# A change to a kernel

A Trainium2 kernel in raw Bass. Each change is traced through the code before it is run; then its result is given, and at the end why.

## The inputs

From the reference program:

~~~python
kernel_name = 'mk_flamingo_gated_d1_seqx_r8_bae4a1'
~~~

The reference program's inputs, by name, type and shape:

~~~text
x: float32 [8, 128, 256]
ctx_2048: float32 [8, 128, 256]
g_xattn: float32 [1]
g_ffn: float32 [1]
L0_xattn_ssm_kernel: float32 [16, 256]
L0_xattn_D: float32 [16]
L0_ffn_w_gate: float32 [1024, 256]
L0_ffn_w_up: float32 [1024, 256]
L0_ffn_w_down: float32 [256, 1024]
~~~

## The kernel

This version passes the check below.

~~~python
from contextlib import ExitStack
import concourse.bass as bass
from concourse import mybir
ALU = mybir.AluOpType
ACT = mybir.ActivationFunctionType
F32 = mybir.dt.float32
BF16 = mybir.dt.bfloat16
AX_X = mybir.AxisListType.X
LN_EPS = 1e-5
Q_EPS = 1e-5
ROUND = 12582912.0
P = 128
HD = 8
HB = HD // 2
PAIRS = 3 * HB * HB
GH = 4
def gated_block(nc, x, ctx_in, g_xattn, g_ffn, filt, D, w_gate, w_up, w_down, out):
    B, S, L = x.shape
    H = filt.shape[0]
    F = w_gate.shape[0]
    NH = 2
    BH = B // NH
    NP = B // 2
    LB = L // P
    KT = L // P
    FT = F // P
    NG = H // GH
    ROWS = LB * BH
    SLOTS = HD
    ACC = SLOTS // 4
    FW = 512
    NF = F // FW
    assert S == P and L == 2 * P and B == 8 and H * HD == P and F == 2 * FW
    with ExitStack() as ctx:
        def sb(name, shape, dt=F32):
            return ctx.enter_context(nc.sbuf_tensor(name, shape, dt))
        def ps(name, shape):
            return ctx.enter_context(nc.psum_tensor(name, shape, F32))
        def sem(name):
            return ctx.enter_context(nc.semaphore(name))
        x_sb = sb("x_sb", [P, B, L])
        ident = sb("ident", [P, P])
        flip = sb("flip", [P, P])
        identb = sb("identb", [P, P], BF16)
        skip = sb("skip", [H, 1])
        toep = sb("toep", [P, H, L])
        kT = sb("kT", [P, NH, NG, ROWS, GH, HD])
        qT = sb("qT", [P, NH, ROWS, H, HD])
        kk = sb("kk", [P, NH, NG, ROWS, GH, PAIRS])
        prod = sb("prod", [P, NH, SLOTS, ROWS, P])
        late = prod[:, 1].rearrange("p s r n -> p (s r n)")
        WN = F * L // P
        xn = late[:, WN:2 * WN].rearrange("p (b l) -> p b l", b=B)
        ctx_sb = sb("ctx_sb", [P, B, L])
        wint = [kT[:, 0].rearrange("p g r h i -> p (g r h i)").bitcast(BF16), sb("wint1", [P, WN], BF16)[:],
                sb("wint2", [P, WN], BF16)[:]]
        wgT = sb("wgT", [P, KT, F], BF16)
        wuT = sb("wuT", [P, KT, F], BF16)
        wdT = sb("wdT", [P, FT, L], BF16)
        x1 = ctx_sb
        ones = sb("ones", [P, P])
        free = kk[:, 0].rearrange("p g r h c -> p (g r h c)")
        ln2 = free[:, 0:B * L].rearrange("p (b l) -> p b l", b=B)
        xq = free[:, B * L:B * L * 3 // 2].bitcast(BF16).rearrange("p (b l) -> p b l", b=B)
        xqT = free[:, B * L * 3 // 2:2 * B * L].bitcast(BF16).rearrange("p (b k t) -> p b k t", b=B, k=KT)
        sig = sb("sig", [P, 2, FW])
        ffn = sb("ffn", [P, 2 * WN])
        hid = [ffn[:, 0:F], ffn[:, F:2 * F], free[:, 2 * B * L:2 * B * L + F], free[:, 2 * B * L + F:2 * B * L + 2 * F]]
        hq = ffn[:, 2 * F:3 * F].bitcast(BF16).rearrange("p (n f) -> p n f", n=2)
        hqT = ffn[:, 3 * F:4 * F].bitcast(BF16).rearrange("p (n f t) -> p n f t", n=2, t=P)
        wraw = [late[:, 0:WN], ffn[:, 0:WN], ffn[:, WN:2 * WN]]
        sigf = sig[:].rearrange("p n c -> p (n c)")
        filt_sb = sigf[0:H, 0:L]
        taps = sigf[0:H, L:2 * L + P]
        junk = sigf.bitcast(BF16)
        y_sb = x_sb
        gains = sb("gains", [P, 2])
        tg = sb("tg", [P, 2])
        warm = sb("warm", [P, 1])
        stats = sb("stats", [P, B, 6])
        mv = sb("mv", [P, B, 2])
        rstd = sb("rstd", [P, B])
        veps = sb("veps", [P, B])
        neghalf = sb("neghalf", [P, B])
        stats2 = sb("stats2", [P, B, 6])
        mv2 = sb("mv2", [P, B, 2])
        rstd2 = sb("rstd2", [P, B])
        veps2 = sb("veps2", [P, B])
        wabs = sb("wabs", [P, 3])
        wscale = sb("wscale", [P, 3])
        winv = sb("winv", [P, 3])
        dscale = sb("dscale", [P, 1])
        roundc = sb("roundc", [P, 1])
        unround = sb("unround", [P, 1])
        amax = sb("amax", [P, B])
        xs = sb("xs", [P, B])
        xinv = sb("xinv", [P, B])
        xrec = sb("xrec", [P, B])
        gs = sb("gs", [P, B])
        us = sb("us", [P, B])
        hm = sb("hm", [P, B])
        hs = sb("hs", [P, B])
        xam = sb("xam", [P, B])
        hrec = sb("hrec", [P, B])
        hinv = sb("hinv", [P, B])
        os_ = sb("os_", [P, B])
        taps_dram = nc.dram_tensor("taps_dram", (H, P + L), F32, kind="Internal").ap()
        conv = ps("conv", [P, 3, 512])
        gate = ps("gate", [P, 512])
        up = ps("up", [P, 2, 512])
        tr = ps("tr", [P, 512])
        acc = ps("acc", [P, 512])
        early = [gate[:], up[:, 0, :], up[:, 1, :], acc[:]]
        trb = tr[:].bitcast(BF16)
        turned = [b.bitcast(BF16) for b in early[0:3]]
        s_ctx = [sem(f"ctx_loaded{i}") for i in range(NH)]
        s_x = [sem(f"x_loaded{i}") for i in range(NH)]
        s_taps = sem("taps_loaded")
        s_skip = sem("skip_loaded")
        s_tapsz = sem("taps_cleared")
        s_tapsd = sem("taps_added")
        s_tapsw = sem("taps_written")
        s_toep = [sem(f"toep_loaded{i}") for i in range(NG)]
        s_g = sem("gains_loaded")
        s_w = [sem(f"w_loaded{i}") for i in range(3)]
        s_const = sem("constants_set")
        s_ident = sem("ident_set")
        s_tg = sem("tanh_done")
        s_st = sem("ln1_stats")
        s_mv = sem("ln1_meanvar")
        s_rs = sem("ln1_rstd")
        s_vp = sem("ln1_veps")
        s_xn = sem("ln1_done")
        s_early = sem("early_transposed")
        s_earlyc = sem("early_copied")
        s_kk0 = sem("first_pairs_formed")
        s_kk = sem("pairs_formed")
        s_conv = sem("head_convolved")
        s_prod = sem("head_products")
        s_add1 = sem("addends_halved_once")
        s_add = sem("addends_halved")
        s_wabs = sem("w_abs_summed")
        s_wsum = sem("w_abs_total")
        s_wsc = sem("w_scales")
        s_dsc = sem("down_scale")
        s_wround = sem("w_rounded")
        s_wT = sem("w_turned")
        s_wTc = sem("w_turned_copied")
        s_wint = sem("w_integers")
        s_mix = sem("pair_mixed")
        s_x1 = sem("residual_done")
        s_mv2 = sem("ln2_meanvar")
        s_ln2 = sem("x_scale_chain")
        s_gs = sem("gate_scale_done")
        s_vp2 = sem("ln2_veps")
        s_rs2 = sem("ln2_rstd")
        s_xq = sem("x_quantised")
        s_xqp = sem("xq_transposed")
        s_xqT = sem("xq_copied")
        s_gate = sem("gate_done")
        s_up = sem("up_done")
        s_sig = sem("sigmoid_done")
        s_hid = sem("hidden_done")
        s_hch = sem("hidden_scale_chain")
        s_os = sem("out_scale_done")
        s_hr = sem("hidden_rounded")
        s_hq = sem("hidden_quantised")
        s_hp = sem("hidden_transposed")
        s_hT = sem("hidden_copied")
        s_y = sem("ffn_done")
        s_fin = sem("final_done")
        s_out = sem("out_stored")
        block = ctx.enter_context(nc.Block())
        WSUM_AT = {0: 3, 1: 7, 2: 10}
        TURN_W_AT = {0: 0, 1: 1, 2: 2}
        MIX_AT = 3
        QX_AT = 5
        XQ_AT = 7
        GU_AT = {0: 8, 1: 10, 2: 12, 3: 14}
        DOWN_AT = {0: 12, 1: 14}
        @block.sync
        def _(sp):
            def load_half(dst, src, s, done):
                sp.dma_start(dst[:, s * BH:(s + 1) * BH, :],
                             src[s * BH:(s + 1) * BH].rearrange("b p l -> p b l")).then_inc(done, 16)
            sp.dma_start(filt_sb, filt).then_inc(s_taps, 16)
            load_half(ctx_sb, ctx_in, 0, s_ctx[0])
            load_half(x_sb, x, 0, s_x[0])
            sp.wait_ge(s_tapsd, 2)
            sp.dma_start(taps_dram, taps).then_inc(s_tapsw, 16)
            load_half(ctx_sb, ctx_in, 1, s_ctx[1])
            sp.wait_ge(s_tapsw, 16)
            for g in range(NG):
                sp.dma_start(toep[:, g * GH:(g + 1) * GH], bass.AP(
                    taps_dram.tensor, g * GH * (P + L), [[1, P], [P + L, GH], [1, L]])).then_inc(s_toep[g], 16)
                if g == 0:
                    load_half(x_sb, x, 1, s_x[1])
            for i, w in enumerate((w_gate, w_up, w_down)):
                sp.dma_start(wraw[i].rearrange("p (t d) -> p t d", d=w.shape[1]),
                             w.rearrange("(t p) d -> p t d", p=P)).then_inc(s_w[i], 16)
            for t in range(B):
                sp.wait_ge(s_fin, t + 1)
                sp.dma_start(out[t], y_sb[:, t, :]).then_inc(s_out, 16)
            sp.wait_ge(s_out, 16 * B)
        def hidden_bank(t):
            return (tr[:] if t < BH or t % 2 == 0 else conv[:, 0, :]).bitcast(BF16)
        def out_bank(t):
            return (acc[:] if t < BH or t % 2 == 0 else conv[:, 1, :])[:, 0:L]
        def mix_bank(p):
            return (acc[:], tr[:], conv[:, 0, :], conv[:, 1, :])[p]
        def form_pairs(eng, s, g):
            kg = kT[:, s, g].rearrange("p r h i -> p (r h) i")
            og = kk[:, s, g].rearrange("p r h c -> p (r h) c")
            n = ROWS * GH
            for blk, i0, j0 in ((0, 0, 0), (1, HB, HB), (2, 0, HB)):
                o = og[:, :, blk * HB * HB:(blk + 1) * HB * HB].rearrange("p n (i j) -> p n i j", i=HB)
                a = kg[:, :, i0:i0 + HB].unsqueeze(3).to_broadcast([P, n, HB, HB])
                b = kg[:, :, j0:j0 + HB].unsqueeze(2).to_broadcast([P, n, HB, HB])
                last = eng.tensor_tensor(o, a, b, ALU.mult)
            return last
        @block.gpsimd
        def _(pool):
            pool.dma_start(skip[:], D.unsqueeze(1)).then_inc(s_skip, 16)
            pool.dma_start(gains[:, 0:1], g_xattn.unsqueeze(0).to_broadcast([P, 1])).then_inc(s_g, 16)
            pool.dma_start(gains[:, 1:2], g_ffn.unsqueeze(0).to_broadcast([P, 1])).then_inc(s_g, 16)
            nc.gpsimd.memset(ident[:], 0.0).then_inc(s_const, 1)
            nc.gpsimd.memset(identb[:], 0.0).then_inc(s_const, 1)
            nc.gpsimd.memset(flip[:], 0.0).then_inc(s_const, 1)
            pool.wait_ge(s_const, 3)
            nc.gpsimd.affine_select(out=ident[:], in_=ident[:], compare_op=ALU.not_equal, fill=1.0,
                                    base=0, pattern=[[-1, P]], channel_multiplier=1).then_inc(s_ident, 1)
            nc.gpsimd.affine_select(out=identb[:], in_=identb[:], compare_op=ALU.not_equal, fill=1.0,
                                    base=0, pattern=[[-1, P]], channel_multiplier=1).then_inc(s_ident, 1)
            nc.gpsimd.affine_select(out=flip[:], in_=flip[:], compare_op=ALU.not_equal, fill=1.0,
                                    base=1 - P, pattern=[[1, P]], channel_multiplier=1).then_inc(s_ident, 1)
            nc.gpsimd.memset(neghalf[:], -0.5).then_inc(s_const, 1)
            nc.gpsimd.memset(ones[:], 1.0).then_inc(s_const, 1)
            pool.wait_ge(s_const, 5)
            def rstd_of_half(s):
                pool.wait_ge(s_vp, s + 1)
                half = slice(s * BH, (s + 1) * BH)
                nc.gpsimd.tensor_tensor(rstd[:, half], veps[:, half], neghalf[:, half], ALU.pow).then_inc(s_rs, 1)
            def pairs(s, g):
                form_pairs(nc.gpsimd, s, g).then_inc(s_kk, 1)
            halved = [0]
            def halve(s, h0, n=GH):
                pool.wait_ge(s_prod, s * H + h0 + n)
                c = slice(h0 * HD, (h0 + n) * HD)
                lo = prod[:, s, 0:4, :, c].rearrange("p s r (h a j) -> p (s r) h a j", a=2, j=HB)
                hi = prod[:, s, 4:8, :, c].rearrange("p s r (h a j) -> p (s r) h a j", a=2, j=HB)
                for a in range(2):
                    nc.gpsimd.tensor_tensor(lo[:, :, :, a], lo[:, :, :, a], hi[:, :, :, 1 - a], ALU.add).then_inc(s_add1, 1)
                halved[0] += 1
                pool.wait_ge(s_add1, 2 * halved[0])
                nc.gpsimd.tensor_tensor(prod[:, s, 0:2, :, c], prod[:, s, 0:2, :, c], prod[:, s, 2:4, :, c],
                                        ALU.add).then_inc(s_add, 1)
            def rstd_of(n, b0, nb):
                pool.wait_ge(s_vp2, n + 1)
                nc.gpsimd.tensor_tensor(rstd2[:, b0:b0 + nb], veps2[:, b0:b0 + nb], neghalf[:, 0:nb],
                                        ALU.pow).then_inc(s_rs2, 1)
            def integers(t):
                pool.wait_ge(s_hr, t + 1)
                if t >= 2:
                    pool.wait_ge(s_hp, t - 1)
                nc.gpsimd.tensor_scalar(hq[:, t % 2, :], hid[t % 4], -ROUND, 1.0, ALU.add,
                                        ALU.mult).then_inc(s_hq, 1)
            rstd_of_half(0)
            pool.wait_ge(s_earlyc, 2)
            pairs(0, 1)
            pairs(0, 2)
            rstd_of_half(1)
            pairs(0, 3)
            pool.wait_ge(s_earlyc, 4)
            pairs(1, 0)
            halve(0, 0)
            pairs(1, 1)
            halve(0, 4)
            halve(0, 8)
            halve(0, 12, 2)
            halve(0, 14, 2)
            pairs(1, 2)
            rstd_of(0, 0, 4)
            halve(1, 0)
            pairs(1, 3)
            halve(1, 4)
            integers(0)
            integers(1)
            halve(1, 8)
            integers(2)
            halve(1, 12, 2)
            halve(1, 14, 2)
            integers(3)
            rstd_of(1, 4, 2)
            rstd_of(2, 6, 2)
            for t in range(BH, B):
                integers(t)
        @block.scalar
        def _(act):
            def copy_k(n, s, lb):
                act.wait_ge(s_early, n + 1)
                nc.scalar.copy(kT[:, s, :, lb * BH:(lb + 1) * BH].rearrange("p g b h i -> p b g (h i)"),
                               early[n % 4].rearrange("p (b g c) -> p b g c", b=BH, g=NG)).then_inc(s_earlyc, 1)
            def copy_q(n, s, lb):
                act.wait_ge(s_early, n + 1)
                nc.scalar.copy(qT[:, s, lb * BH:(lb + 1) * BH].rearrange("p b h i -> p (b h i)"),
                               early[n % 4]).then_inc(s_earlyc, 1)
            def sum_abs(i):
                act.wait_ge(s_w[i], 16)
                if i:
                    act.wait_ge(s_wabs, i)
                else:
                    act.wait_ge(s_tapsw, 16)
                nc.scalar.activation(junk, wraw[i], ACT.Abs, accum_out=wabs[:, i:i + 1]).then_inc(s_wabs, 1)
            def round_weight(i):
                act.wait_ge(s_wsc, 2 * (i + 1))
                nc.scalar.activation(wraw[i], wraw[i], ACT.Identity, bias=roundc[:],
                                     scale=winv[:, i:i + 1]).then_inc(s_wround, 1)
            def sign_weight(i):
                act.wait_ge(s_wround, i + 1)
                if i == 0:
                    act.wait_ge(s_kk, NG - 1)
                nc.scalar.activation(wint[i], wraw[i], ACT.Sign, bias=unround[:]).then_inc(s_wint, 1)
            def copy_weight(i):
                for c in range(2):
                    n = 2 * i + c
                    act.wait_ge(s_wT, n + 1)
                    dst = (wgT, wuT)[i][:, c, :] if i < 2 else \
                        wdT[:, c * 4:(c + 1) * 4, :].rearrange("p f o -> p (f o)")
                    nc.scalar.copy(dst, turned[n % 3]).then_inc(s_wTc, 1)
            act.wait_ge(s_tapsz, 3)
            nc.scalar.activation(warm[:], roundc[:], ACT.Sigmoid)
            for lb in range(LB):
                copy_k(lb, 0, lb)
            for lb in range(LB):
                copy_k(2 + lb, 1, lb)
            act.wait_ge(s_g, 32)
            nc.scalar.activation(tg[:], gains[:], ACT.Tanh).then_inc(s_tg, 1)
            act.wait_ge(s_tapsz, 3)
            for lb in range(LB):
                copy_q(4 + lb, 0, lb)
            sum_abs(0)
            for lb in range(LB):
                copy_q(6 + lb, 1, lb)
            sum_abs(1)
            round_weight(0)
            sign_weight(0)
            sum_abs(2)
            round_weight(1)
            sign_weight(1)
            round_weight(2)
            sign_weight(2)
            for i in range(3):
                copy_weight(i)
            def copy_xq(n, b0, nb):
                act.wait_ge(s_xqp, n + 1)
                nc.scalar.copy(xqT[:, b0:b0 + nb].rearrange("p b k t -> p (b k t)"), trb[:, 0:nb * L]).then_inc(s_xqT, 1)
            def sigmoid(t):
                for f in range(NF):
                    n = NF * t + f
                    act.wait_ge(s_gate, n + 1)
                    if n >= 2:
                        act.wait_ge(s_hid, n - 1)
                    nc.scalar.activation(sig[:, n % 2, :], gate[:], ACT.Sigmoid,
                                         scale=gs[:, t:t + 1]).then_inc(s_sig, 1)
            def round_hidden(t):
                act.wait_ge(s_hch, 4 * (t + 1))
                nc.scalar.activation(hid[t % 4], hid[t % 4], ACT.Identity, bias=roundc[:],
                                     scale=hinv[:, t:t + 1]).then_inc(s_hr, 1)
            def copy_hidden(t):
                act.wait_ge(s_hp, t + 1)
                if t >= 2:
                    act.wait_ge(s_y, t - 1)
                nc.scalar.copy(hqT[:, t % 2].rearrange("p f t -> p (f t)"), hidden_bank(t)).then_inc(s_hT, 1)
            act.wait_ge(s_wabs, 3)
            act.wait_ge(s_gs, 1)
            copy_xq(0, 0, 4)
            sigmoid(0)
            round_hidden(0)
            sigmoid(1)
            round_hidden(1)
            copy_hidden(0)
            sigmoid(2)
            copy_hidden(1)
            round_hidden(2)
            sigmoid(3)
            copy_hidden(2)
            round_hidden(3)
            copy_hidden(3)
            copy_xq(1, 4, 2)
            act.wait_ge(s_gs, 2)
            sigmoid(4)
            round_hidden(4)
            copy_xq(2, 6, 2)
            sigmoid(5)
            round_hidden(5)
            act.wait_ge(s_gs, 3)
            copy_hidden(4)
            sigmoid(6)
            copy_hidden(5)
            round_hidden(6)
            sigmoid(7)
            copy_hidden(6)
            round_hidden(7)
            copy_hidden(7)
        @block.vector
        def _(dve):
            nc.vector.memset(taps, 0.0).then_inc(s_tapsz, 1)
            nc.vector.memset(roundc[:], ROUND).then_inc(s_tapsz, 1)
            nc.vector.memset(unround[:], -ROUND).then_inc(s_tapsz, 1)
            dve.wait_ge(s_taps, 16)
            dve.wait_ge(s_skip, 16)
            dve.wait_ge(s_tapsz, 3)
            nc.vector.tensor_copy(taps[:, 0:L], filt_sb[:, ::-1]).then_inc(s_tapsd, 1)
            dve.wait_ge(s_tapsd, 1)
            nc.vector.tensor_tensor(taps[:, L - 1:L], taps[:, L - 1:L], skip[:], ALU.add).then_inc(s_tapsd, 1)
            def ln_stats(s):
                half = slice(s * BH, (s + 1) * BH)
                dve.wait_ge(s_x[s], 16)
                for b in range(s * BH, (s + 1) * BH):
                    nc.vector.bn_stats(stats[:, b], x_sb[:, b]).then_inc(s_st, 1)
                dve.wait_ge(s_st, (s + 1) * BH)
                for b in range(s * BH, (s + 1) * BH):
                    nc.vector.bn_aggr(mv[:, b], stats[:, b]).then_inc(s_mv, 1)
                dve.wait_ge(s_mv, (s + 1) * BH)
                nc.vector.tensor_scalar(veps[:, half], mv[:, half, 1], LN_EPS, None, ALU.add).then_inc(s_vp, 1)
            def ln_apply(s):
                dve.wait_ge(s_rs, s + 1)
                for b in range(s * BH, (s + 1) * BH):
                    nc.vector.tensor_scalar(xn[:, b].rearrange("p (a l) -> p a l", a=LB)[:, :, ::-1],
                                            x_sb[:, b].rearrange("p (a l) -> p a l", a=LB), mv[:, b, 0:1],
                                            rstd[:, b:b + 1], ALU.subtract, ALU.mult).then_inc(s_xn, 1)
            ln_stats(0)
            dve.wait_ge(s_earlyc, 2)
            form_pairs(nc.vector, 0, 0).then_inc(s_kk0, 1)
            ln_apply(0)
            ln_stats(1)
            def products(s, h):
                n = s * H + h
                dve.wait_ge(s_conv, n + 1)
                z = conv[:, n % 3, 0:ROWS * PAIRS].rearrange("p (r c) -> p r c", r=ROWS)
                zac = z[:, :, 0:2 * HB * HB].rearrange("p r (i j) -> p r i j", i=HD)
                zb = z[:, :, 2 * HB * HB:PAIRS].rearrange("p r (i j) -> p r i j", i=HB)
                q = qT[:, s, :, h]
                pr = prod[:, s, :, :, h * HD:(h + 1) * HD].rearrange("p s r j -> p r s j")
                nc.vector.tensor_tensor(pr[:, :, :, 0:HB], q.unsqueeze(3).to_broadcast([P, ROWS, HD, HB]),
                                        zac, ALU.mult)
                nc.vector.tensor_tensor(pr[:, :, 0:HB, HB:HD], q[:, :, 0:HB].unsqueeze(3).to_broadcast([P, ROWS, HB, HB]),
                                        zb, ALU.mult)
                nc.vector.tensor_tensor(pr[:, :, HB:HD, HB:HD], q[:, :, HB:HD].unsqueeze(3).to_broadcast([P, ROWS, HB, HB]),
                                        zb.rearrange("p r i j -> p r j i"), ALU.mult).then_inc(s_prod, 1)
            def weight_scale(i):
                dve.wait_ge(s_wsum, i + 1)
                c = slice(i, i + 1)
                nc.vector.tensor_scalar(wscale[:, c], tr[:, c], 1.0 / (F * L), Q_EPS, ALU.mult, ALU.add).then_inc(s_wsc, 1)
                dve.wait_ge(s_wsc, 2 * i + 1)
                nc.vector.reciprocal(winv[:, c], wscale[:, c]).then_inc(s_wsc, 1)
            dve.wait_ge(s_earlyc, 6)
            for h in range(H):
                if h == 1:
                    ln_apply(1)
                for i in range(3):
                    if h == WSUM_AT[i] + 2:
                        weight_scale(i)
                products(0, h)
            dve.wait_ge(s_tg, 1)
            nc.vector.tensor_tensor(dscale[:], wscale[:, 2:3], tg[:, 1:2], ALU.mult).then_inc(s_dsc, 1)
            dve.wait_ge(s_wint, 1)
            def residual(p):
                dve.wait_ge(s_mix, p + 1)
                two = slice(2 * p, 2 * p + 2)
                nc.vector.scalar_tensor_tensor(
                    out=x1[:, two].rearrange("p b l -> p (b l)"), in0=mix_bank(p), scalar=tg[:, 0:1],
                    in1=x_sb[:, two].rearrange("p b l -> p (b l)"), op0=ALU.mult, op1=ALU.add).then_inc(s_x1, 1)
                dve.wait_ge(s_x1, p + 1)
                for b in (2 * p, 2 * p + 1):
                    nc.vector.bn_stats(stats2[:, b], x1[:, b]).then_inc(s_mv2, 1)
            def mean_var(b0, nb):
                dve.wait_ge(s_mv2, 2 * b0 + nb)
                for b in range(b0, b0 + nb):
                    nc.vector.bn_aggr(mv2[:, b], stats2[:, b]).then_inc(s_mv2, 1)
                dve.wait_ge(s_mv2, 2 * (b0 + nb))
                nc.vector.tensor_scalar(veps2[:, b0:b0 + nb], mv2[:, b0:b0 + nb, 1], LN_EPS, None, ALU.add).then_inc(s_vp2, 1)
            ln2_steps = [0]
            def quantise_x(n, b0, nb):
                bs = slice(b0, b0 + nb)
                def step(ins, wait=True):
                    ins.then_inc(s_ln2, 1)
                    ln2_steps[0] += 1
                    if wait:
                        dve.wait_ge(s_ln2, ln2_steps[0])
                for b in range(b0, b0 + nb):
                    step(nc.vector.tensor_scalar(ln2[:, b], x1[:, b], mv2[:, b, 0:1], None, ALU.subtract), b == b0 + nb - 1)
                step(nc.vector.tensor_reduce(amax[:, bs], ln2[:, bs], AX_X, ALU.max, apply_absolute_value=True))
                dve.wait_ge(s_rs2, n + 1)
                step(nc.vector.tensor_tensor(xam[:, bs], amax[:, bs], rstd2[:, bs], ALU.mult))
                step(nc.vector.tensor_scalar(xs[:, bs], xam[:, bs], Q_EPS, 1.0 / 127, ALU.max, ALU.mult))
                step(nc.vector.reciprocal(xrec[:, bs], xs[:, bs]))
                step(nc.vector.tensor_tensor(xinv[:, bs], xrec[:, bs], rstd2[:, bs], ALU.mult))
                for b in range(b0, b0 + nb):
                    step(nc.vector.tensor_scalar(ln2[:, b], ln2[:, b], xinv[:, b:b + 1], ROUND, ALU.mult, ALU.add),
                         b == b0 + nb - 1)
                nc.vector.tensor_scalar(xq[:, bs].rearrange("p b l -> p (b l)"), ln2[:, bs].rearrange("p b l -> p (b l)"),
                                        -ROUND, None, ALU.add).then_inc(s_xq, 1)
                nc.vector.tensor_scalar(gs[:, bs], xs[:, bs], wscale[:, 0:1], None, ALU.mult).then_inc(s_gs, 1)
                step(nc.vector.tensor_scalar(us[:, bs], xs[:, bs], wscale[:, 1:2], None, ALU.mult), False)
            def hidden(t):
                for f in range(NF):
                    n = NF * t + f
                    dve.wait_ge(s_sig, n + 1)
                    dve.wait_ge(s_up, n + 1)
                    if t >= 4:
                        dve.wait_ge(s_hq, t - 3)
                    elif n == 0:
                        dve.wait_ge(s_wint, 3)
                    nc.vector.tensor_tensor(hid[t % 4][:, f * FW:(f + 1) * FW], up[:, n % 2, :],
                                            sig[:, n % 2, :], ALU.mult).then_inc(s_hid, 1)
                dve.wait_ge(s_hid, NF * (t + 1))
                c = slice(t, t + 1)
                def step(k, ins):
                    ins.then_inc(s_hch, 1)
                    dve.wait_ge(s_hch, 4 * t + k)
                dve.wait_ge(s_ln2, us_ready[t])
                step(1, nc.vector.tensor_reduce(hm[:, c], hid[t % 4], AX_X, ALU.max, apply_absolute_value=True))
                step(2, nc.vector.tensor_scalar(hs[:, c], hm[:, c], us[:, c], Q_EPS, ALU.mult, ALU.max))
                step(3, nc.vector.reciprocal(hrec[:, c], hs[:, c]))
                nc.vector.tensor_scalar(hinv[:, c], hrec[:, c], us[:, c], 127.0, ALU.mult, ALU.mult).then_inc(s_hch, 1)
                nc.vector.tensor_scalar(os_[:, c], hs[:, c], dscale[:], 1.0 / 127, ALU.mult, ALU.mult).then_inc(s_os, 1)
            def final(t):
                dve.wait_ge(s_y, t + 1)
                dve.wait_ge(s_os, t + 1)
                nc.vector.scalar_tensor_tensor(
                    out=y_sb[:, t], in0=out_bank(t), scalar=os_[:, t:t + 1],
                    in1=x1[:, t], op0=ALU.mult, op1=ALU.add).then_inc(s_fin, 1)
            us_ready = {}
            for k in range(H):
                products(1, k)
                if k == MIX_AT:
                    residual(0)
                    residual(1)
                    mean_var(0, 4)
                if k == QX_AT:
                    quantise_x(0, 0, 4)
                    us_ready |= {t: ln2_steps[0] for t in range(4)}
                for t in range(BH):
                    if k == GU_AT.get(t):
                        hidden(t)
                    if k == DOWN_AT.get(t):
                        final(t)
            final(2)
            residual(2)
            mean_var(4, 2)
            residual(3)
            mean_var(6, 2)
            quantise_x(1, 4, 2)
            us_ready |= {t: ln2_steps[0] for t in (4, 5)}
            final(3)
            quantise_x(2, 6, 2)
            us_ready |= {t: ln2_steps[0] for t in (6, 7)}
            hidden(4)
            hidden(5)
            final(4)
            hidden(6)
            final(5)
            hidden(7)
            final(6)
            final(7)
        @block.tensor
        def _(pe):
            def turn_input(n, src, b0, lb):
                if n >= 4:
                    pe.wait_ge(s_earlyc, n - 3)
                for i in range(BH):
                    block_in = src[:, b0 + i, lb * P:(lb + 1) * P]
                    last = nc.tensor.transpose(early[n % 4][:, i * P:(i + 1) * P], block_in, ident[:])
                last.then_inc(s_early, 1)
            pe.wait_ge(s_ident, 3)
            pe.wait_ge(s_ctx[0], 16)
            for lb in range(LB):
                turn_input(lb, ctx_sb, 0, lb)
            pe.wait_ge(s_ctx[1], 16)
            for lb in range(LB):
                turn_input(2 + lb, ctx_sb, BH, lb)
            pe.wait_ge(s_xn, BH)
            for lb in range(LB):
                turn_input(4 + lb, xn, 0, lb)
            def convolve(s, h):
                n = s * H + h
                if h % GH == 0:
                    g = h // GH
                    if s == 0:
                        pe.wait_ge(s_toep[g], 16)
                    if s == 0 and g == 0:
                        pe.wait_ge(s_kk0, 1)
                    else:
                        pe.wait_ge(s_kk, s * NG + g)
                if n >= 3:
                    pe.wait_ge(s_prod, n - 2)
                z = conv[:, n % 3, 0:ROWS * PAIRS]
                pairs = kk[:, s, h // GH, :, h % GH, :]
                half = BH * PAIRS
                nc.tensor.matmul(z[:, half:2 * half], toep[:, h, 0:P], pairs[:, 0:BH], start=True, stop=False,
                                 skip_group_check=True)
                nc.tensor.matmul(z, toep[:, h, P:L], pairs, start=False, stop=True,
                                 skip_group_check=True).then_inc(s_conv, 1)
            def sum_weight(i):
                pe.wait_ge(s_wabs, i + 1)
                pe.wait_ge(s_const, 5)
                if i:
                    pe.wait_ge(s_wsc, 2 * i - 1)
                nc.tensor.matmul(tr[:, i:i + 1], ones[:], wabs[:, i:i + 1], start=True, stop=True).then_inc(s_wsum, 1)
            def turn_weight(i):
                pe.wait_ge(s_wint, i + 1)
                for c in range(2):
                    n = 2 * i + c
                    if n >= 3:
                        pe.wait_ge(s_wTc, n - 2)
                    for q in range(8):
                        if i < 2:
                            src = wint[i][:, q * L + c * P:q * L + (c + 1) * P]
                        else:
                            f, o = c * 4 + q // 2, q % 2
                            src = wint[i][:, o * F + f * P:o * F + (f + 1) * P]
                        last = nc.tensor.transpose(turned[n % 3][:, q * P:(q + 1) * P], src, identb[:])
                    last.then_inc(s_wT, 1)
            for h in range(H):
                convolve(0, h)
                if h == 2:
                    pe.wait_ge(s_xn, 2 * BH)
                    for lb in range(LB):
                        turn_input(6 + lb, xn, BH, lb)
                for i in range(3):
                    if h == WSUM_AT[i]:
                        sum_weight(i)
            def mix(p):
                s = p // 2
                pe.wait_ge(s_add, (NG + 1) * (s + 1))
                dst = mix_bank(p)
                for i in range(2):
                    for lb in range(LB):
                        c = (i * LB + lb) * P
                        for a in range(ACC):
                            last = nc.tensor.matmul(dst[:, c:c + P], prod[:, s, a, lb * BH + 2 * (p % 2) + i, :], flip[:],
                                                    start=(a == 0), stop=(a == ACC - 1))
                last.then_inc(s_mix, 1)
            def turn_xq(n, b0, nb):
                pe.wait_ge(s_xq, n + 1)
                for b in range(nb):
                    for k in range(KT):
                        c = (b * KT + k) * P
                        last = nc.tensor.transpose(trb[:, c:c + P], xq[:, b0 + b, k * P:(k + 1) * P], identb[:])
                last.then_inc(s_xqp, 1)
            def gate_up(t):
                if t in (0, 4, 6):
                    pe.wait_ge(s_xqT, {0: 1, 4: 2, 6: 3}[t])
                if t == 0:
                    pe.wait_ge(s_wTc, 6)
                for f in range(NF):
                    n = NF * t + f
                    if n:
                        pe.wait_ge(s_sig, n)
                    for k in range(KT):
                        last = nc.tensor.matmul(gate[:], xqT[:, t, k, :], wgT[:, k, f * FW:(f + 1) * FW],
                                                start=(k == 0), stop=(k == KT - 1))
                    last.then_inc(s_gate, 1)
                    if n >= 2:
                        pe.wait_ge(s_hid, n - 1)
                    for k in range(KT):
                        last = nc.tensor.matmul(up[:, n % 2, :], xqT[:, t, k, :], wuT[:, k, f * FW:(f + 1) * FW],
                                                start=(k == 0), stop=(k == KT - 1))
                    last.then_inc(s_up, 1)
            def turn_hidden(t):
                pe.wait_ge(s_hq, t + 1)
                for f in range(FT):
                    last = nc.tensor.transpose(hidden_bank(t)[:, f * P:(f + 1) * P], hq[:, t % 2, f * P:(f + 1) * P], identb[:])
                last.then_inc(s_hp, 1)
            def down(t):
                pe.wait_ge(s_hT, t + 1)
                if 0 < t <= BH:
                    pe.wait_ge(s_fin, t)
                elif t > BH + 1:
                    pe.wait_ge(s_fin, t - 1)
                elif t == 0:
                    pe.wait_ge(s_x1, 2)
                for f in range(FT):
                    last = nc.tensor.matmul(out_bank(t), hqT[:, t % 2, f, :], wdT[:, f, :],
                                            start=(f == 0), stop=(f == FT - 1))
                last.then_inc(s_y, 1)
            for k in range(H):
                convolve(1, k)
                for i in range(3):
                    if k == TURN_W_AT[i]:
                        if i == 0:
                            pe.wait_ge(s_earlyc, 8)
                        turn_weight(i)
                if k == MIX_AT:
                    mix(0)
                    mix(1)
                if k == XQ_AT:
                    turn_xq(0, 0, 4)
                for t in range(BH):
                    if k == GU_AT.get(t):
                        gate_up(t)
                    if t in DOWN_AT and k == DOWN_AT[t] - 1:
                        if t:
                            pe.wait_ge(s_hT, t)
                        turn_hidden(t)
                    if k == DOWN_AT.get(t):
                        down(t)
            pe.wait_ge(s_hT, 2)
            turn_hidden(2)
            pe.wait_ge(s_prod, 2 * H)
            down(2)
            mix(2)
            mix(3)
            pe.wait_ge(s_hT, 3)
            turn_hidden(3)
            down(3)
            pe.wait_ge(s_hT, 4)
            turn_xq(1, 4, 2)
            gate_up(4)
            pe.wait_ge(s_xqT, 2)
            turn_xq(2, 6, 2)
            gate_up(5)
            pe.wait_ge(s_xqT, 3)
            turn_hidden(4)
            gate_up(6)
            down(4)
            pe.wait_ge(s_x1, 4)
            turn_hidden(5)
            down(5)
            gate_up(7)
            pe.wait_ge(s_hT, 5)
            turn_hidden(6)
            down(6)
            pe.wait_ge(s_hT, 6)
            turn_hidden(7)
            down(7)
_INS = ['x', 'ctx_2048', 'g_xattn', 'g_ffn', 'L0_xattn_ssm_kernel', 'L0_xattn_D', 'L0_ffn_w_gate', 'L0_ffn_w_up',
        'L0_ffn_w_down']
def kernel(**inputs):
    import numpy as np
    import concourse.bacc as bacc
    from concourse.bass_utils import run_bass_kernel_spmd
    nc = bacc.Bacc("TRN2", target_bir_lowering=False, num_devices=1)
    arrays, args = {}, []
    for name in _INS:
        a = np.ascontiguousarray(inputs[name])
        arrays[name] = a
        args.append(nc.dram_tensor(name, a.shape, mybir.dt.from_np(a.dtype), kind="ExternalInput").ap())
    x = inputs['x']
    args.append(nc.dram_tensor("out", x.shape, F32, kind="ExternalOutput").ap())
    gated_block(nc, *args)
    r = run_bass_kernel_spmd(nc, [arrays], core_ids=[0])
    return r.results[0]["out"]
~~~

## The check

Each version is built for the chip and then run in the instruction-level simulator with its race detector on. The run must end, and the outputs must be finite and agree with the reference within bounds. A version can fail by a data race, a semaphore race, a deadlock, NaN or inf, wrong values, a read of memory that it has not written, or a refusal by the build. The simulator fills memory that was never written with NaN and refuses most reads of bytes that still belong to an earlier tile. The race detector takes semaphore waits and drains, with what follows from them, as order. Queue order serves between TensorE's matmuls and transposes, except in the row-tile case below; on another engine it does not order a compute instruction's write after an earlier compute instruction's read, whatever the distance. It also counts as data races, when nothing orders them, two engines on one PSUM bank and 32-partition quadrant, reads included; two matmuls from different row tiles of one tiling mode into one bank and quadrant; and two Pool instructions in which different Q7 cores both read or both write the same 16 partitions, the cores being counted from each operand's start partition. A wait on an engine's compute instruction covers its earlier compute instructions. Most reads of SBUF or PSUM bytes last written under another tensor's name are refused, padding included.

## Change 1, to the kernel above

~~~diff
--- before.py
+++ after.py
@@ -86,6 +86,7 @@
         mv2 = sb("mv2", [P, B, 2])
         rstd2 = sb("rstd2", [P, B])
         veps2 = sb("veps2", [P, B])
+        negmean = sb("negmean", [P, BH])
         wabs = sb("wabs", [P, 3])
         wscale = sb("wscale", [P, 3])
         winv = sb("winv", [P, 3])
@@ -152,6 +153,10 @@
         s_mv2 = sem("ln2_meanvar")
         s_ln2 = sem("x_scale_chain")
         s_gs = sem("gate_scale_done")
+        s_nm = sem("negated_mean")
+        s_center = sem("x1_centred")
+        s_xinv = sem("x_inverse_scale")
+        s_lnr = sem("x_rounded")
         s_vp2 = sem("ln2_veps")
         s_rs2 = sem("ln2_rstd")
         s_xq = sem("x_quantised")
@@ -171,13 +176,11 @@
         s_fin = sem("final_done")
         s_out = sem("out_stored")
         block = ctx.enter_context(nc.Block())
-        WSUM_AT = {0: 3, 1: 7, 2: 10}
-        TURN_W_AT = {0: 0, 1: 1, 2: 2}
-        MIX_AT = 3
-        QX_AT = 5
-        XQ_AT = 7
-        GU_AT = {0: 8, 1: 10, 2: 12, 3: 14}
-        DOWN_AT = {0: 12, 1: 14}
+        WSUM_AT = {0: 6, 1: 9, 2: 14}
+        TURN_W_AT = {0: -1, 1: 1, 2: 5}
+        MIX_AT = 4
+        XQ_AT = 9
+        GU_AT = {0: 10, 1: 12, 2: 14}
         @block.sync
         def _(sp):
             def load_half(dst, src, s, done):
@@ -190,14 +193,20 @@
             sp.dma_start(taps_dram, taps).then_inc(s_tapsw, 16)
             load_half(ctx_sb, ctx_in, 1, s_ctx[1])
             sp.wait_ge(s_tapsw, 16)
-            for g in range(NG):
+            def load_toep(g):
                 sp.dma_start(toep[:, g * GH:(g + 1) * GH], bass.AP(
                     taps_dram.tensor, g * GH * (P + L), [[1, P], [P + L, GH], [1, L]])).then_inc(s_toep[g], 16)
-                if g == 0:
-                    load_half(x_sb, x, 1, s_x[1])
-            for i, w in enumerate((w_gate, w_up, w_down)):
+            def load_weight(i, w):
                 sp.dma_start(wraw[i].rearrange("p (t d) -> p t d", d=w.shape[1]),
                              w.rearrange("(t p) d -> p t d", p=P)).then_inc(s_w[i], 16)
+            load_toep(0)
+            load_half(x_sb, x, 1, s_x[1])
+            load_toep(1)
+            load_weight(0, w_gate)
+            load_toep(2)
+            load_weight(1, w_up)
+            load_toep(3)
+            load_weight(2, w_down)
             for t in range(B):
                 sp.wait_ge(s_fin, t + 1)
                 sp.dma_start(out[t], y_sb[:, t, :]).then_inc(s_out, 16)
@@ -206,6 +215,8 @@
             return (tr[:] if t < BH or t % 2 == 0 else conv[:, 0, :]).bitcast(BF16)
         def out_bank(t):
             return (acc[:] if t < BH or t % 2 == 0 else conv[:, 1, :])[:, 0:L]
+        def gate_bank(n):
+            return gate[:] if n < NF * BH or n % 2 == 0 else conv[:, 2, :]
         def mix_bank(p):
             return (acc[:], tr[:], conv[:, 0, :], conv[:, 1, :])[p]
         def form_pairs(eng, s, g):
@@ -221,8 +232,6 @@
         @block.gpsimd
         def _(pool):
             pool.dma_start(skip[:], D.unsqueeze(1)).then_inc(s_skip, 16)
-            pool.dma_start(gains[:, 0:1], g_xattn.unsqueeze(0).to_broadcast([P, 1])).then_inc(s_g, 16)
-            pool.dma_start(gains[:, 1:2], g_ffn.unsqueeze(0).to_broadcast([P, 1])).then_inc(s_g, 16)
             nc.gpsimd.memset(ident[:], 0.0).then_inc(s_const, 1)
             nc.gpsimd.memset(identb[:], 0.0).then_inc(s_const, 1)
             nc.gpsimd.memset(flip[:], 0.0).then_inc(s_const, 1)
@@ -233,6 +242,8 @@
                                     base=0, pattern=[[-1, P]], channel_multiplier=1).then_inc(s_ident, 1)
             nc.gpsimd.affine_select(out=flip[:], in_=flip[:], compare_op=ALU.not_equal, fill=1.0,
                                     base=1 - P, pattern=[[1, P]], channel_multiplier=1).then_inc(s_ident, 1)
+            pool.dma_start(gains[:, 0:1], g_xattn.unsqueeze(0).to_broadcast([P, 1])).then_inc(s_g, 16)
+            pool.dma_start(gains[:, 1:2], g_ffn.unsqueeze(0).to_broadcast([P, 1])).then_inc(s_g, 16)
             nc.gpsimd.memset(neghalf[:], -0.5).then_inc(s_const, 1)
             nc.gpsimd.memset(ones[:], 1.0).then_inc(s_const, 1)
             pool.wait_ge(s_const, 5)
@@ -267,9 +278,8 @@
             rstd_of_half(0)
             pool.wait_ge(s_earlyc, 2)
             pairs(0, 1)
-            pairs(0, 2)
+            pairs(0, 3)
             rstd_of_half(1)
-            pairs(0, 3)
             pool.wait_ge(s_earlyc, 4)
             pairs(1, 0)
             halve(0, 0)
@@ -279,16 +289,16 @@
             halve(0, 12, 2)
             halve(0, 14, 2)
             pairs(1, 2)
+            pairs(1, 3)
             rstd_of(0, 0, 4)
             halve(1, 0)
-            pairs(1, 3)
             halve(1, 4)
             integers(0)
+            halve(1, 8)
             integers(1)
-            halve(1, 8)
-            integers(2)
             halve(1, 12, 2)
             halve(1, 14, 2)
+            integers(2)
             integers(3)
             rstd_of(1, 4, 2)
             rstd_of(2, 6, 2)
@@ -318,7 +328,8 @@
             def sign_weight(i):
                 act.wait_ge(s_wround, i + 1)
                 if i == 0:
-                    act.wait_ge(s_kk, NG - 1)
+                    act.wait_ge(s_kk, NG // 2)
+                    act.wait_ge(s_kk0, NG // 2)
                 nc.scalar.activation(wint[i], wraw[i], ACT.Sign, bias=unround[:]).then_inc(s_wint, 1)
             def copy_weight(i):
                 for c in range(2):
@@ -347,10 +358,21 @@
             sum_abs(2)
             round_weight(1)
             sign_weight(1)
+            copy_weight(0)
             round_weight(2)
             sign_weight(2)
-            for i in range(3):
-                copy_weight(i)
+            copy_weight(1)
+            copy_weight(2)
+            act.wait_ge(s_nm, 1)
+            for b in range(BH):
+                nc.scalar.activation(ln2[:, b], x1[:, b], ACT.Identity, bias=negmean[:, b:b + 1]).then_inc(s_center, 1)
+            act.wait_ge(s_xinv, 1)
+            for b in range(BH):
+                nc.scalar.activation(ln2[:, b], ln2[:, b], ACT.Identity, bias=roundc[:],
+                                     scale=xinv[:, b:b + 1]).then_inc(s_lnr, 1)
+            act.wait_ge(s_lnr, BH)
+            nc.scalar.activation(xq[:, 0:BH].rearrange("p b l -> p (b l)"), ln2[:, 0:BH].rearrange("p b l -> p (b l)"),
+                                 ACT.Identity, bias=unround[:]).then_inc(s_xq, 1)
             def copy_xq(n, b0, nb):
                 act.wait_ge(s_xqp, n + 1)
                 nc.scalar.copy(xqT[:, b0:b0 + nb].rearrange("p b k t -> p (b k t)"), trb[:, 0:nb * L]).then_inc(s_xqT, 1)
@@ -360,7 +382,7 @@
                     act.wait_ge(s_gate, n + 1)
                     if n >= 2:
                         act.wait_ge(s_hid, n - 1)
-                    nc.scalar.activation(sig[:, n % 2, :], gate[:], ACT.Sigmoid,
+                    nc.scalar.activation(sig[:, n % 2, :], gate_bank(n), ACT.Sigmoid,
                                          scale=gs[:, t:t + 1]).then_inc(s_sig, 1)
             def round_hidden(t):
                 act.wait_ge(s_hch, 4 * (t + 1))
@@ -375,30 +397,30 @@
             act.wait_ge(s_gs, 1)
             copy_xq(0, 0, 4)
             sigmoid(0)
+            sigmoid(1)
             round_hidden(0)
-            sigmoid(1)
-            round_hidden(1)
             copy_hidden(0)
             sigmoid(2)
+            round_hidden(1)
             copy_hidden(1)
+            sigmoid(3)
             round_hidden(2)
-            sigmoid(3)
             copy_hidden(2)
             round_hidden(3)
             copy_hidden(3)
             copy_xq(1, 4, 2)
             act.wait_ge(s_gs, 2)
             sigmoid(4)
-            round_hidden(4)
             copy_xq(2, 6, 2)
             sigmoid(5)
-            round_hidden(5)
+            round_hidden(4)
             act.wait_ge(s_gs, 3)
             copy_hidden(4)
             sigmoid(6)
+            round_hidden(5)
             copy_hidden(5)
+            sigmoid(7)
             round_hidden(6)
-            sigmoid(7)
             copy_hidden(6)
             round_hidden(7)
             copy_hidden(7)
@@ -433,6 +455,7 @@
             dve.wait_ge(s_earlyc, 2)
             form_pairs(nc.vector, 0, 0).then_inc(s_kk0, 1)
             ln_apply(0)
+            form_pairs(nc.vector, 0, 2).then_inc(s_kk0, 1)
             ln_stats(1)
             def products(s, h):
                 n = s * H + h
@@ -459,7 +482,7 @@
                 if h == 1:
                     ln_apply(1)
                 for i in range(3):
-                    if h == WSUM_AT[i] + 2:
+                    if h == WSUM_AT[i] + 1:
                         weight_scale(i)
                 products(0, h)
             dve.wait_ge(s_tg, 1)
@@ -481,6 +504,21 @@
                 dve.wait_ge(s_mv2, 2 * (b0 + nb))
                 nc.vector.tensor_scalar(veps2[:, b0:b0 + nb], mv2[:, b0:b0 + nb, 1], LN_EPS, None, ALU.add).then_inc(s_vp2, 1)
             ln2_steps = [0]
+            def quantise_first():
+                bs = slice(0, BH)
+                def step(ins):
+                    ins.then_inc(s_ln2, 1)
+                    ln2_steps[0] += 1
+                    dve.wait_ge(s_ln2, ln2_steps[0])
+                dve.wait_ge(s_center, BH)
+                step(nc.vector.tensor_reduce(amax[:, bs], ln2[:, bs], AX_X, ALU.max, apply_absolute_value=True))
+                dve.wait_ge(s_rs2, 1)
+                step(nc.vector.tensor_tensor(xam[:, bs], amax[:, bs], rstd2[:, bs], ALU.mult))
+                step(nc.vector.tensor_scalar(xs[:, bs], xam[:, bs], Q_EPS, 1.0 / 127, ALU.max, ALU.mult))
+                step(nc.vector.reciprocal(xrec[:, bs], xs[:, bs]))
+                nc.vector.tensor_tensor(xinv[:, bs], xrec[:, bs], rstd2[:, bs], ALU.mult).then_inc(s_xinv, 1)
+                nc.vector.tensor_scalar(gs[:, bs], xs[:, bs], wscale[:, 0:1], None, ALU.mult).then_inc(s_gs, 1)
+                step(nc.vector.tensor_scalar(us[:, bs], xs[:, bs], wscale[:, 1:2], None, ALU.mult))
             def quantise_x(n, b0, nb):
                 bs = slice(b0, b0 + nb)
                 def step(ins, wait=True):
@@ -536,32 +574,35 @@
                 products(1, k)
                 if k == MIX_AT:
                     residual(0)
+                if k == MIX_AT + 1:
                     residual(1)
                     mean_var(0, 4)
-                if k == QX_AT:
-                    quantise_x(0, 0, 4)
+                    nc.vector.tensor_scalar(negmean[:], mv2[:, 0:BH, 0], -1.0, None, ALU.mult).then_inc(s_nm, 1)
+                if k == MIX_AT + 3:
+                    quantise_first()
                     us_ready |= {t: ln2_steps[0] for t in range(4)}
                 for t in range(BH):
-                    if k == GU_AT.get(t):
+                    if k == GU_AT.get(t, H) + 1:
                         hidden(t)
-                    if k == DOWN_AT.get(t):
-                        final(t)
-            final(2)
+            final(0)
+            hidden(3)
+            final(1)
             residual(2)
             mean_var(4, 2)
             residual(3)
             mean_var(6, 2)
             quantise_x(1, 4, 2)
             us_ready |= {t: ln2_steps[0] for t in (4, 5)}
-            final(3)
+            final(2)
             quantise_x(2, 6, 2)
             us_ready |= {t: ln2_steps[0] for t in (6, 7)}
+            final(3)
             hidden(4)
             hidden(5)
+            hidden(6)
             final(4)
-            hidden(6)
+            hidden(7)
             final(5)
-            hidden(7)
             final(6)
             final(7)
         @block.tensor
@@ -589,10 +630,10 @@
                     g = h // GH
                     if s == 0:
                         pe.wait_ge(s_toep[g], 16)
-                    if s == 0 and g == 0:
-                        pe.wait_ge(s_kk0, 1)
+                    if s == 0 and g % 2 == 0:
+                        pe.wait_ge(s_kk0, g // 2 + 1)
                     else:
-                        pe.wait_ge(s_kk, s * NG + g)
+                        pe.wait_ge(s_kk, s * NG // 2 + (g // 2 if s == 0 else g) + 1)
                 if n >= 3:
                     pe.wait_ge(s_prod, n - 2)
                 z = conv[:, n % 3, 0:ROWS * PAIRS]
@@ -631,6 +672,8 @@
                 for i in range(3):
                     if h == WSUM_AT[i]:
                         sum_weight(i)
+            pe.wait_ge(s_earlyc, 8)
+            turn_weight(0)
             def mix(p):
                 s = p // 2
                 pe.wait_ge(s_add, (NG + 1) * (s + 1))
@@ -657,9 +700,9 @@
                 for f in range(NF):
                     n = NF * t + f
                     if n:
-                        pe.wait_ge(s_sig, n)
+                        pe.wait_ge(s_sig, n if n <= NF * BH else n - 1)
                     for k in range(KT):
-                        last = nc.tensor.matmul(gate[:], xqT[:, t, k, :], wgT[:, k, f * FW:(f + 1) * FW],
+                        last = nc.tensor.matmul(gate_bank(n), xqT[:, t, k, :], wgT[:, k, f * FW:(f + 1) * FW],
                                                 start=(k == 0), stop=(k == KT - 1))
                     last.then_inc(s_gate, 1)
                     if n >= 2:
@@ -689,8 +732,6 @@
                 convolve(1, k)
                 for i in range(3):
                     if k == TURN_W_AT[i]:
-                        if i == 0:
-                            pe.wait_ge(s_earlyc, 8)
                         turn_weight(i)
                 if k == MIX_AT:
                     mix(0)
@@ -699,19 +740,20 @@
                     turn_xq(0, 0, 4)
                 for t in range(BH):
                     if k == GU_AT.get(t):
+                        if t == 2:
+                            turn_hidden(0)
                         gate_up(t)
-                    if t in DOWN_AT and k == DOWN_AT[t] - 1:
-                        if t:
-                            pe.wait_ge(s_hT, t)
-                        turn_hidden(t)
-                    if k == DOWN_AT.get(t):
-                        down(t)
+            down(0)
+            pe.wait_ge(s_hT, 1)
+            turn_hidden(1)
+            gate_up(3)
+            down(1)
+            pe.wait_ge(s_prod, 2 * H)
+            mix(2)
+            mix(3)
             pe.wait_ge(s_hT, 2)
             turn_hidden(2)
-            pe.wait_ge(s_prod, 2 * H)
             down(2)
-            mix(2)
-            mix(3)
             pe.wait_ge(s_hT, 3)
             turn_hidden(3)
             down(3)
@@ -727,8 +769,8 @@
             down(4)
             pe.wait_ge(s_x1, 4)
             turn_hidden(5)
+            gate_up(7)
             down(5)
-            gate_up(7)
             pe.wait_ge(s_hT, 5)
             turn_hidden(6)
             down(6)
~~~

### Trace

1. Hunks in order.
- New SBUF `negmean` [P,4]; new semaphores `s_nm`, `s_center`, `s_xinv`, `s_lnr`.
- Schedule tables: `WSUM_AT` 6/9/14, `TURN_W_AT` -1/1/5, `MIX_AT` 4, `XQ_AT` 9, `GU_AT` 10/12/14; `QX_AT` and `DOWN_AT` go.
- SP interleaves toeplitz and weight loads. `gate_bank(n)` adds conv bank 2 from n=8, odd.
- Pool: gains DMAs later, `pairs(0,2)` dropped, `pairs(1,3)` earlier, `integers` and `halve` reordered.
- ACT: `sign_weight(0)` waits, `copy_weight` spread out, first x quantisation added, sigmoid/round order changed.
- DVE: `form_pairs(0,2)`, `weight_scale` one head after the sum, `quantise_first`, hidden/final order.
- PE: `convolve` waits, `turn_weight(0)` after the first loop, `gate_up` wait, tail order.

2. Pair counts. Pool raises `s_kk`: (0,1)=1, (0,3)=2, (1,0)=3, (1,1)=4, (1,2)=5, (1,3)=6. PE waits `s * NG // 2 + (g // 2 if s == 0 else g) + 1`: s=0 g=1 gives 1, g=3 gives 2; s=1 gives 3,4,5,6. The even groups wait `s_kk0` 1 and 2, raised by DVE for g=0 and g=2. Every group matches its producer. `sign_weight(0)` overwrites `kT[:, 0]` as `wint[0]`; its readers are two Pool and two DVE formations, and it waits `s_kk` 2 and `s_kk0` 2. Covered.

3. Weight sums. PE `sum_weight` follows heads 6, 9, 14; DVE `weight_scale` precedes products 7, 10, 15. Does a cycle form? `sum_weight(1)` needs `s_wabs` 2, which ACT gives after `copy_q(7)`, needing only transposes issued after head 2. `sum_weight(2)` needs `s_wabs` 3; ACT reaches it after `round_weight(0)` (`s_wsc` 2, head 7). PE's waits on `s_wsc` 1 and 3 separate tr writes from DVE's reads. No cycle.

4. Weight turning. `turn_weight(0)` runs once, since k never equals -1, after `s_earlyc` 8, so gate, up0, up1 and acc are read out. n=3 waits `s_wTc` 1, n=4 waits 2, n=5 waits 3. ACT gives 1 and 2 in `copy_weight(0)`, which stands after `sign_weight(1)`; 3 comes after `sign_weight(2)`, whose `s_wsc` 6 DVE raises at head 15. PE at k=5 thus meets everything.

5. Mix. At k=4, `mix(0)` needs `s_add` 5, Pool's five halvings of s=0. `mix(1)` writes tr, last read by `weight_scale(2)`; `convolve(1,4)` already waited `s_prod` 18, later on DVE. `mean_var(0,4)` waits `s_mv2` 4, raises it to 8 and waits 8, then `negmean` reads `mv2`: a same-engine read covered by that wait.

6. The new ACT chain. Does ACT write `ln2` while PE still reads it as `kk[:, 0]`? DVE passed `s_conv` 16 before raising `s_nm`, and ACT waits `s_nm` 1. Are the x1 rows complete? Both residuals waited `s_x1` first. The Trainium skill (DVE page) says the drain does not make a same-engine read-after-write safe, so ACT's own reread of `ln2` matters: ACT waits `s_xinv`, raised by DVE after `s_center` 4, so centring is complete; the amax read is also finished, since its step waited. The last activation waits `s_lnr` 4. `xinv` follows waits on amax, xam, xs and xrec; `gs` and `us` read `xs` after its step. Operands are [P,1] SBUF pointers, legal for ACTIVATE. The scalar page gives scale and bias as one fused multiply-add, so the round is to integer at ROUND, and subtracting ROUND is exact.

7. `s_xq` now has ACT raise it first and DVE twice more. Can DVE's raise satisfy PE's wait for 1? DVE reaches `quantise_x(1)` after `final(0)`, which needs `s_y` 1, downstream of `turn_xq(0)`. The increments are ordered. `s_ln2` is 5 after `quantise_first` and `us_ready` holds 5: amax, xam, xs, xrec, us.

8. Liveness around it. DVE at k=7 waits `s_center`; ACT must finish `copy_weight(2)`, needing `turn_weight(2)` at PE k=5, already issued before `convolve(1,7)`. `s_rs2` 1 comes from Pool after `pairs(1,3)`, before any halving of s=1. PE at k=9 waits `s_xq`; DVE gave `s_xinv` at k=7 with only `s_conv` 24 needed. Progress holds.

9. Gate trips. `gate_up(0)` at PE k=10 needs no hidden. `hidden(0)` is at DVE k=11, needing `convolve(1,11)`, issued after it. `gate_up(1)` at k=12 waits `s_hid` 1, 2. `turn_hidden(0)` at k=14 waits `s_hq` 1: Pool is past `halve(1,4)` (`s_prod` 24), and ACT `round_hidden(0)` follows `sigmoid(1)`, whose `s_hid` 1, 2 exist. `gate_up(2)` needs `s_hid` 3, 4 from DVE k=13, fed by `convolve(1,13)`. `hidden(2)` is at k=15; `hidden(3)` follows `final(0)`, and `down(0)` precedes `gate_up(3)`. That releases too.

10. Middle tail. `turn_hidden(1)` needs `integers(1)`, behind `halve(1,8)` (`s_prod` 28). `mix(2)` waits `s_add` 10; both short halvings need `s_prod` 30, 32 and precede `integers(2)`. conv banks 0 and 1 are free by `s_prod` 32. `down(2)` waits `s_fin` 2, `final(1)`, placed before `residual(2)`. `down(3)` waits `s_fin` 3, `final(2)`, after `quantise_x(1)`, whose `s_rs2` 2 needs `integers(3)`, needing `copy_hidden(2)` only. No loop closes back.

11. Alternating gate banks. n=8 uses gate and waits `s_sig` 8. n=9 uses conv bank 2, waits 8; its last reader, `products` n=29, is behind `s_prod` 32. n=10 waits 9, exactly the sigmoid of n=8; n=11 waits 10, the sigmoid of n=9; n=15 waits 14, the sigmoid of n=13. ACT uses the same function. conv banks 0 and 1 serve hidden and out only, so no bank is shared.

12. Last trips. `hidden(6)` precedes `final(4)`: it needs `sigmoid(6)`, after `copy_hidden(4)`, after `turn_hidden(4)`, issued before `gate_up(6)`. `gate_up(7)` needs `s_hid` 13, 14 from `hidden(6)`. `turn_hidden(5)` ahead of it needs `round_hidden(5)`, after `sigmoid(6)`; available. `down(5)` uses conv bank 1 after `s_x1` 4. `down(6)` waits `s_fin` 5 and `down(7)` 6; finals run 0 to 7, matching SP.

13. Remaining places. Early weight loads land in `late[0:2048]` and `ffn`, unused then; `xn` starts at 2048. `products(1,0)` still waits `s_wint` 1. `hidden(0)` still waits `s_wint` 3 before touching `ffn`. `negmean` adds 16 bytes to roughly 203.5 KiB (x, ctx, toep, kT, qT, kk, prod, weights, ffn and small tensors) of about 208 KiB: it fits.

14. Weighing: no fault was met. The riskiest new access is ACT's in-place rounding of `ln2` against DVE's amax read, closed by `act.wait_ge(s_xinv, 1)`; next is conv bank 2, closed by the `n - 1` wait. The forecast is a pass.

Verdict before the run: it passes the check (chance of passing: 88 in 100).

### Result

The version passed the check.

## Why change 1 passed

A near version read memory that it had not written, or went out of bounds:

~~~text
RuntimeError: Attempt to read data for sbuf tensor wscale (id: 39) accessed memory that's uninitialized
~~~

From that version to this one:

~~~diff
--- before.py
+++ after.py
@@ -483,5 +483,5 @@
                     ln_apply(1)
                 for i in range(3):
-                    if h == WSUM_AT[i] + 2:
+                    if h == WSUM_AT[i] + 1:
                         weight_scale(i)
                 products(0, h)
~~~

The easiest place to break is the pairing of `WSUM_AT` with the DVE loop `for h in range(H)`, where H is 16: HD is 8, and `H * HD == P` gives 128 / 8. The change moves the third sum to head 14, and `if h == WSUM_AT[i] + 1:` calls `weight_scale(i)` at heads 7, 10 and 15. Head 15 is the last trip, so all three columns of `wscale` are written before the loop ends.

The near version keeps `+ 2`. That gives 8, 11 and 16, and 16 is no trip of `range(H)`, so `weight_scale(2)` is never emitted. After the loop `nc.vector.tensor_tensor(dscale[:], wscale[:, 2:3], tg[:, 1:2], ALU.mult)` reads column 2, which nothing wrote. The message names `wscale` as uninitialized; it names no instruction, but in the near version this is the only emitted read of column 2, and columns 0 and 1 are written before they are read. In the older table the third sum stood at 10, and `+ 2` gave 12, inside the loop.

From the code, the near version would also leave `s_wsc` at 4, while `round_weight(2)` waits for 6; that stall was not run separately.

The rule comes from the code (a trip that must exist) and from the message (a read of unwritten memory).

On a chip. No chip run of this version is shown, and a pass in the simulator leaves that open.

The trace in hindsight. The forecast was right. Step 3 decided it: "DVE `weight_scale` precedes products 7, 10, 15" is true, although it does not remark that 15 is the last trip.

False:
- Step 3, "needing only transposes issued after head 2": `s_wabs` 2 also needs `s_w[1]` 16 and `s_wabs` 1.
- Step 8, "with only `s_conv` 24 needed": `quantise_first` also waits `s_center` 4 and `s_rs2` 1.
- Step 10, "needing `copy_hidden(2)` only": `integers(3)` waits `s_hr` 4 and `s_hp` 2, and `round_hidden(3)` waits `s_hch` 16.
- Step 11, "serve hidden and out only": `mix(2)` and `mix(3)` also use conv banks 0 and 1.
- Step 13, "roughly 203.5 KiB": the printed shapes sum to 207736 bytes, about 202.9 KiB, before any padding.

The pass settles these doubts for the simulator.

To carry over. When a change moves the trip of a schedule table, add the offset that each consumer uses and check that the sum is still a trip of the unrolled loop; a call whose trip does not exist is silently left out.
